# A change to a kernel

A Trainium2 kernel in Tile for eight cores. Each change is traced through the code before it is run; then its result is given, and at the end why.

## The inputs

From the reference program:

~~~python
kernel_name = 'mk_seq_postln_d1_jaxref_r8_f66fdf'
~~~

The reference program's inputs, by name, type and shape, before any split over the cores:

~~~text
L0_attn_x: bfloat16 [1, 2048, 128]
L0_attn_Wq: bfloat16 [128, 128]
L0_attn_bq: bfloat16 [128]
L0_attn_Wk: bfloat16 [128, 128]
L0_attn_bk: bfloat16 [128]
L0_attn_Wv: bfloat16 [128, 128]
L0_attn_bv: bfloat16 [128]
L0_attn_Wo: bfloat16 [128, 128]
L0_attn_bo: bfloat16 [128]
L0_ffn_router_w: bfloat16 [8, 128]
L0_ffn_expert_gate: bfloat16 [8, 128, 256]
L0_ffn_expert_up: bfloat16 [8, 128, 256]
L0_ffn_expert_down: bfloat16 [8, 256, 128]
L0_ffn_shared_gate: bfloat16 [128, 256]
L0_ffn_shared_up: bfloat16 [128, 256]
L0_ffn_shared_down: bfloat16 [256, 128]
~~~

## The kernel

This version passes the check below. Parts that the changes do not touch are left out, as marked.

~~~python
from concourse import mybir, bass
import contextlib
BF = mybir.dt.bfloat16
F32 = mybir.dt.float32
ACTF = mybir.ActivationFunctionType
OP = mybir.AluOpType
AX = mybir.AxisListType
PSUM = bass.MemoryType.PSUM
ET = mybir.EngineType
def input_shard_spec():
    return {}
def kernel(tc, ins, outs):
    nc = tc.nc
    x = ins["L0_attn_x"][0]
    out = outs[0][0]
    SC = 1.0 / (8.0 ** 0.5)
    LIM = 1.0e26
    pid = nc.sync.partition_id()
    pidt = nc.tensor.partition_id()
    pidv = nc.vector.partition_id()
    es = contextlib.ExitStack()
    with es:
        cst = es.enter_context(tc.tile_pool(name="cst", bufs=1))
        wk = es.enter_context(tc.tile_pool(name="wk", bufs=2))
        pp = es.enter_context(tc.tile_pool(name="pp", bufs=10))
        ps_m = es.enter_context(tc.tile_pool(name="ps_m", bufs=3, space=PSUM))
        ps_a = es.enter_context(tc.tile_pool(name="ps_a", bufs=1, space=PSUM))
        es_s = contextlib.ExitStack()
        ps_s = es_s.enter_context(tc.tile_pool(name="ps_s", bufs=2, space=PSUM))
        ones = cst.tile([128, 128], BF, name="ones")
        nc.gpsimd.memset(ones[:], 1.0)
        hm16 = cst.tile([128, 16], BF, name="hm16")
        nc.gpsimd.affine_select(out=hm16[:], in_=ones[:, 0:16], pattern=[[-8, 16]], compare_op=OP.is_ge,
                                fill=0.0, base=0, channel_multiplier=1)
        nc.gpsimd.affine_select(out=hm16[:], in_=hm16[:], pattern=[[8, 16]], compare_op=OP.is_ge,
                                fill=0.0, base=7, channel_multiplier=-1)
        ident = cst.tile([128, 128], BF, name="ident")
        nc.gpsimd.affine_select(out=ident[:], in_=ones[:], pattern=[[-1, 128]], compare_op=OP.is_equal,
                                fill=0.0, base=0, channel_multiplier=1)
        warm = cst.tile([128, 1], F32, name="warm")
        xd = cst.tile([128, 2, 128], BF, name="xd")
        wraw = cst.tile([128, 4, 128], BF, name="wraw")
        bcol = cst.tile([128, 4], BF, name="bcol")
        rw = cst.tile([8, 128], BF, name="rw")
        GU = cst.tile([128, 9, 512], BF, name="GU")
        DN = cst.tile([128, 9, 2, 128], BF, name="DN")
        with tc.manual_schedule(engines={ET.SP, ET.Activation}):
# ... lines 48 to 50 left out
            nc.scalar.dma_start(out=bcol[:, 1:2], in_=ins["L0_attn_bk"].rearrange("(p o) -> p o", o=1))
            nc.scalar.activation(out=warm[:], in_=ones[:, 0:1], func=ACTF.Exp)
            nc.sync.dma_start(out=xd[:, 0, :], in_=x[bass.ds((7 - pid) * 128, 128), :])
            nc.sync.dma_start(out=xd[:, 1, :], in_=x[bass.ds((8 + pid) * 128, 128), :])
# ... lines 55 to 59 left out
        def load_experts():
            nc.vector.memset(GU[:, :, 255:257], 0.0)
            nc.vector.memset(DN[:, :, 0, 0:1], 0.0)
            nc.sync.dma_start(out=GU[:, 8, 0:256], in_=ins["L0_ffn_shared_gate"][:, :])
            nc.sync.dma_start(out=GU[:, 8, 256:512], in_=ins["L0_ffn_shared_up"][:, :])
            nc.sync.dma_start(out=GU[:, 0:8, 0:256], in_=ins["L0_ffn_expert_gate"].rearrange("e d f -> d e f"))
            nc.sync.dma_start(out=GU[:, 0:8, 256:512], in_=ins["L0_ffn_expert_up"].rearrange("e d f -> d e f"))
            nc.sync.dma_start(out=DN[:, 0:8], in_=ins["L0_ffn_expert_down"].rearrange("e (p t) d -> p e t d", t=2))
            nc.sync.dma_start(out=DN[:, 8], in_=ins["L0_ffn_shared_down"].rearrange("(p t) d -> p t d", t=2))
        with tc.manual_schedule(engines={ET.PE, ET.Activation, ET.DVE, ET.Pool}):
            strip = cst.tile([128, 17], F32, name="strip")
            nc.vector.memset(strip[:, 0:8], 1.0)
            nc.vector.memset(strip[:, 8:17], 0.0)
            am = cst.tile([128, 9], BF, name="am")
            bm = cst.tile([128, 9], BF, name="bm")
            va = cst.tile([128, 7, 16, 18], BF, name="va")
            acc = ps_a.tile([128, 16, 2, 9], F32, name="acc")
            km = cst.tile([128, 2, 128], BF, name="km")
            vm = cst.tile([128, 2, 16, 9], BF, name="vm")
            kall = cst.tile([128, 8, 2, 128], BF, name="kall")
            vall = cst.tile([128, 8, 2, 144], BF, name="vallx")
            bcf = cst.tile([128, 3], F32, name="bcf")
            dum = cst.tile([128, 512], BF, name="dum")
            nc.vector.memset(dum[:], 0.0)
            hmx = cst.tile([128, 16, 128], BF, name="hmx")
            nc.vector.tensor_copy(out=hmx[:], in_=hm16[:].unsqueeze(2).broadcast_to([128, 16, 128]))
            mhalf = cst.tile([128, 1], F32, name="mhalf")
            nc.gpsimd.memset(mhalf[:], -0.5)
            nc.gpsimd.memset(vm[:, :, :, 8:9], 1.0)
            iota8 = cst.tile([128, 8], F32, name="iota8")
            R3 = cst.tile([128, 136], BF, name="R3")
            id4 = cst.tile([128, 128, 4], BF, name="id4")
            row0 = cst.tile([128, 128], BF, name="row0")
            rwp = cst.tile([128, 128], BF, name="rwp")
            bop = cst.tile([128, 128], BF, name="bop")
            id2 = cst.tile([128, 128, 2], BF, name="id2")
            identF = cst.tile([128, 128], F32, name="identF")
            def consts2():
                nc.gpsimd.tensor_copy(out=identF[:], in_=ident[:])
            def consts3():
                nc.gpsimd.affine_select(out=row0[:], in_=ones[:], pattern=[[0, 128]], compare_op=OP.is_ge, fill=0.0,
                                        base=0, channel_multiplier=-1)
                nc.gpsimd.memset(rwp[:], 0.0)
                nc.gpsimd.tensor_copy(out=rwp[0:8, :], in_=rw[:])
                nc.gpsimd.memset(bop[:], 0.0)
                nc.gpsimd.tensor_copy(out=bop[:, 0:1], in_=bcol[:, 3:4])
                nc.gpsimd.iota(iota8[:], [[1, 8]], base=0, channel_multiplier=0, allow_small_or_imprecise_dtypes=True)
                nc.gpsimd.tensor_scalar(out=R3[:, 0:128], in0=ident[:], scalar1=-1.0 / 128.0, scalar2=1.0, op0=OP.add, op1=OP.mult)
                nc.gpsimd.tensor_copy(out=id2[:], in_=ident[:].unsqueeze(2).broadcast_to([128, 128, 2]))
                nc.gpsimd.tensor_copy(out=id4[:], in_=ident[:].unsqueeze(2).broadcast_to([128, 128, 4]))
            wT = cst.tile([128, 3, 128], BF, name="wT")
            xdT = cst.tile([128, 2, 128], BF, name="xdT")
            bdq = cst.tile([128, 2, 16, 128], BF, name="bdq")
            qb = cst.tile([128, 2, 128], BF, name="qb")
            sels = {s_: nc.tensor.snap((s_ + pidt) // 8, min_val=0, max_val=1) for s_ in range(1, 8)}
            slots = {s_: nc.tensor.snap(16 - 2 * s_ - (s_ + pidt) // 8, min_val=0, max_val=15) for s_ in range(1, 8)}
            def mb(shape, dt=F32, name="fb"):
                return ps_m.tile(shape, dt, name=name, tag="m")
            def sb(shape, dt=F32, name="hb"):
                return ps_s.tile(shape, dt, name=name, tag="s")
            for s_ in (1,):
                pz = sb([128, 512])
                nc.tensor.matmul(pz[:, 0:256], dum[:, 0:128], dum[:].rearrange("p (o w) -> p o w", o=2)[:, bass.ds(sels[s_], 1), :],
                                 start=True, stop=True)
            def dummy(n, w=512):
                for _ in range(n):
                    pz = sb([128, 512])
                    nc.tensor.matmul(pz[:, 0:w], dum[:, 0:128], dum[:, 0:w], start=True, stop=True)
            def transposes(dst, srcs, alloc=mb, eng=None):
                n = len(srcs)
                pt = alloc([128, n, 128], BF, "pt")
                for i, s_ in enumerate(srcs):
                    nc.tensor.transpose(out=pt[:, i, :], in_=s_, identity=ident[:])
                (eng or nc.vector.tensor_copy)(out=dst, in_=pt[:])
            def q_proj(which, slot, alloc=mb):
                p = alloc([128, 128], F32, "pq")
                nc.tensor.matmul(p[:], wT[:, 0, :], xdT[:, slot, :], start=True, stop=True)
                nc.vector.tensor_scalar(out=qb[:, which, :], in0=p[:], scalar1=bcf[:, 0:1], scalar2=None, op0=OP.add)
            def q_bd(which, lo, hi):
                nc.vector.tensor_tensor(out=bdq[:, which, lo:hi, :], in0=qb[:, which, :].unsqueeze(1).broadcast_to([128, hi - lo, 128]),
                                        in1=hmx[:, lo:hi, :], op=OP.mult)
            es_c = contextlib.ExitStack()
            ysend = [cst.tile([128, 128], BF, name="ysendA"), cst.tile([128, 128], BF, name="ysendB")]
            every = [cst.tile([64, 8, 2, 128], BF, name="everyA"), cst.tile([64, 8, 2, 128], BF, name="everyB")]
            fsend = cst.tile([16, 2], F32, name="fsend")
            fevery = cst.tile([16, 8, 2], F32, name="fevery")
            cc = es_c.enter_context(tc.collective(replica_groups=[list(range(8))],
                                                  shared_outs=[kall[:], vall[:], every[0][:], every[1][:], fevery[:]], sems=5))
            def k_proj(w, alloc):
                p = alloc([128, 128], F32, "pk1")
                nc.tensor.matmul(p[:], wT[:, 1, :], xdT[:, w, :], start=True, stop=True)
                nc.scalar.activation(out=km[:, w, :], in_=p[:], func=ACTF.Identity, bias=bcf[:, 1:2])
            def keep(n):
                for _ in range(n):
                    nc.tensor.matmul(acc[:].rearrange("p a b c -> p (a b c)")[:, 0:128], dum[:, 0:128], dum[:, 0:128], start=True, stop=True)
            def head():
                dummy(2)
                keep(1)
                transposes(wT[:, 0:2, :], [wraw[:, 0, :], wraw[:, 1, :]], sb, nc.scalar.copy)
                nc.gpsimd.tensor_copy(out=bcf[:, 0:2], in_=bcol[:, 0:2])
                keep(2)
                transposes(xdT[:, 0:1, :], [xd[:, 0, :]], sb)
                keep(4)
                q_proj(0, 0, sb)
                k_proj(0, mb)
                q_bd(0, 0, 4)
                q_bd(0, 4, 8)
                transposes(xdT[:, 1:2, :], [xd[:, 1, :]], mb, nc.scalar.copy)
                keep(2)
                transposes(wT[:, 2:3, :], [wraw[:, 2, :]], mb, nc.scalar.copy)
                keep(5)
                k_proj(1, mb)
                p = mb([128, 128], F32, "pq")
                nc.tensor.matmul(p[:], wT[:, 0, :], xdT[:, 1, :], start=True, stop=True)
                nc.scalar.activation(out=qb[:, 1, :], in_=p[:], func=ACTF.Identity, bias=bcf[:, 0:1])
                q_bd(0, 8, 12)
                q_bd(0, 12, 16)
                QK(0, 0)
                p = mb([128, 2, 16, 8], F32, "pv")
                for w in range(2):
                    nc.tensor.matmul(p[:, w].rearrange("p h d -> p (h d)"), xdT[:, w, :], wT[:, 2, :], start=True, stop=True)
                QK(0, 1)
                cc.remote_dma_broadcast_einops(kall[:], km[:], remote_sem=cc.sems[3], repeat="R p w f -> S p R w f")
                cc.wait_inc(cc.sems[3], 16, acquire=[kall[:]])
                EXP(0, 0)
                nc.scalar.copy(out=vm[:, :, :, 0:8], in_=p[:])
                cc.remote_dma_broadcast_einops(vall[:], vm[:].rearrange("p w h d -> p w (h d)"), remote_sem=cc.sems[4], repeat="R p w f -> S p R w f")
                cc.wait_inc(cc.sems[4], 16, acquire=[vall[:]])
                EXP(0, 1)
                q_bd(1, 0, 4)
                q_bd(1, 4, 8)
                q_bd(1, 8, 12)
                q_bd(1, 12, 16)
            def masks():
                nc.vector.tensor_copy(out=am[:], in_=strip[:, bass.ds(pidv, 9)])
                nc.vector.tensor_scalar(out=bm[:], in0=am[:], scalar1=-1.0, scalar2=1.0, op0=OP.mult, op1=OP.add)
            def v_mixed():
                for c0, m, src in ((0, am, vall[:, 1:8, 0, :]), (9, bm, vall[:, 0:7, 1, :])):
                    nc.vector.tensor_tensor(out=va[:, :, :, c0:c0 + 9], in0=src.rearrange("p r (h d) -> p r h d", h=16),
                                            in1=m[:, 7:0:-1].unsqueeze(2).unsqueeze(3).broadcast_to([128, 7, 16, 9]), op=OP.mult)
            R1 = cst.tile([128, 136], BF, name="R1")
            R2 = cst.tile([128, 136], BF, name="R2")
            R4 = cst.tile([128, 8], BF, name="R4")
            R5 = cst.tile([128, 2, 136], BF, name="R5")
            rwT = cst.tile([128, 8], BF, name="rwT")
            def hilo(src, hi, lo):
                nc.vector.tensor_copy(out=hi, in_=src)
                nc.vector.tensor_tensor(out=lo, in0=src, in1=hi, op=OP.subtract)
            def prep1():
                pr = mb([128, 128], BF, "pr")
                nc.tensor.transpose(out=pr[:], in_=rwp[:], identity=ident[:])
                nc.vector.tensor_copy(out=rwT[:], in_=pr[:, 0:8])
                nc.vector.tensor_copy(out=bcf[:, 2:3], in_=bcol[:, 2:3])
            def prep2():
                pr = mb([128, 8], F32, "pr2")
                nc.tensor.matmul(pr[:], R3[:, 0:128], rwT[:], start=True, stop=True)
                hilo(pr[:], R3[:, 128:136], R4[:])
            def prep3():
                pw = mb([128, 136], F32, "pw")
                nc.tensor.matmul(pw[:], wraw[:, 3, :], R3[:], start=True, stop=False, skip_group_check=True)
                nc.tensor.matmul(pw[:, 128:136], wraw[:, 3, :], R4[:], start=False, stop=True, skip_group_check=True)
                hilo(pw[:], R1[:], R2[:])
            def prep4():
                pb = mb([128, 136], F32, "pb")
                nc.tensor.matmul(pb[:], bop[:], R3[:], start=True, stop=False, skip_group_check=True)
                nc.tensor.matmul(pb[:, 128:136], bop[:], R4[:], start=False, stop=True, skip_group_check=True)
                hilo(pb[:], R5[:, 0, :], R5[:, 1, :])
            def send(w):
                cc.remote_dma_broadcast_einops(every[w][:], ysend[w][:], remote_sem=cc.sems[w], repeat="R (p t) f -> S p R t f", sizes={"t": 2})
                cc.wait_inc(cc.sems[w], 16, acquire=[every[w][:]])
            def send_flag():
                cc.remote_dma_broadcast_einops(fevery[:], fsend[:], remote_sem=cc.sems[2], repeat="R p f -> S p R f")
                cc.wait_inc(cc.sems[2], 16, acquire=[fevery[:]])
            ov = out.rearrange("(n p t) f -> p n t f", p=64, t=2)
            def store(w):
                if w == 0:
                    nc.sync.dma_start(out=ov[:, 0:8], in_=every[0][:, ::-1])
                else:
                    nc.sync.dma_start(out=ov[:, 8:16], in_=every[1][:])
            units = []
            kf = kall[:].rearrange("p r w t -> p (r w) t")
            vf = vall[:].rearrange("p r w f -> p (r w) f")
            vmf = vm[:].rearrange("p w h d -> p w (h d)")
            def add_slot(qs, kt, vaug, diag=False):
                for u in range(2):
                    units.append((qs, kt, vaug, diag, u))
            def mixed(s_):
                add_slot(bass.ds(sels[s_], 1), kf[:, bass.ds(slots[s_], 1), :].rearrange("p o t -> p (o t)"), lambda H: va[:, 7 - s_, H, :])
            def near(w, k, diag):
                add_slot(w, km[:, k, :], lambda H: vmf[:, k, 9 * H:9 * H + 9], diag=diag)
            def far(r):
                add_slot(1, kall[:, r, 0, :], lambda H: vall[:, r, 0, 9 * H:9 * H + 9])
            near(0, 0, True)
            near(1, 1, True)
            for s_ in range(1, 8):
                mixed(s_)
            for r_ in range(8):
                far(r_)
            NU = len(units)
            sps, pts = {}, {}
            def QK(i, part=None):
                qs, kt, vaug, diag, u = units[i]
                if part is not None:
                    sps[i, part] = ps_s.tile([128, 1, 512], F32, name="sp", tag="s")
                else:
                    sps[i] = ps_s.tile([128, 2, 512], F32, name="sp", tag="s")
                for gg in range(2) if part is None else (part,):
                    h0 = 8 * u + 4 * gg
                    if isinstance(qs, int):
                        rhs = bdq[:, qs, h0:h0 + 4, :].rearrange("p h q -> p (h q)")
                    else:
                        rhs = bdq[:, qs, h0:h0 + 4, :].rearrange("p o h q -> p (o h q)")
                    dst = sps[i][:, gg, :] if part is None else sps[i, part][:, 0, :]
                    nc.tensor.matmul(dst, kt, rhs, start=True, stop=True)
            def EXP(i, part=None):
                if i not in pts:
                    pts[i] = pp.tile([128, 8, 128], BF, name="pt_", tag="p")
                pt = pts[i]
                h = slice(0, 8) if part is None else slice(4 * part, 4 * part + 4)
                src = sps[i] if part is None else sps[i, part]
                nc.scalar.activation(out=pt[:, h].rearrange("p h q -> p (h q)"), in_=src[:].rearrange("p g c -> p (g c)"),
                                     func=ACTF.Exp, scale=SC)
                if units[i][3] and part != 0:
                    nc.gpsimd.affine_select(out=pt[:], in_=pt[:], pattern=[[0, 8], [1, 128]], compare_op=OP.is_ge,
                                            fill=0.0, base=0, channel_multiplier=-1)
            opened = []
            def PV(i):
                qs, kt, vaug, diag, u = units[i]
                pt = pts.pop(i)
                for h in range(8):
                    H = 8 * u + h
                    dst = acc[:, H, qs, :] if isinstance(qs, int) else acc[:, H, :, :].rearrange("p w f -> p (w f)")
                    nc.tensor.matmul(dst, pt[:, h, :], vaug(H), start=not opened, stop=(i == NU - 1 and H == 15), skip_group_check=True)
                    opened.append(1)
            okc = cst.tile([128, 2], F32, name="okc")
            def check(w, rin):
                m = wk.tile([128, 16], F32, name="chk")
                return [lambda: nc.vector.tensor_scalar(out=m[:], in0=rin[:], scalar1=LIM, scalar2=None, op0=OP.is_le),
                        lambda: nc.vector.scalar_tensor_tensor(out=m[:], in0=rin[:], scalar=1.0 / LIM, in1=m[:], op0=OP.is_ge, op1=OP.mult),
                        lambda: nc.vector.tensor_reduce(out=okc[:, w:w + 1], in_=m[:], axis=AX.X, op=OP.add)]
            class Tail:
                pass
            def mk_tail(x_ap, dst, pool):
                T = Tail()
                def small(name, w=1, dt=F32):
                    return wk.tile([128, w], dt, name=name)
                def rstd(var, nm):
                    ve = small("ve" + nm)
                    nc.vector.tensor_scalar(out=ve[:], in0=var, scalar1=1e-5, scalar2=None, op0=OP.add)
                    rs = small("rs" + nm)
                    nc.gpsimd.tensor_tensor(out=rs[:], in0=ve[:], in1=mhalf[:], op=OP.pow)
                    return rs
                def norm():
                    num = acc[:, :, 0, :]
                    rin = small("rin", 16)
                    nc.vector.reciprocal(out=rin[:], in_=num[:, :, 8])
                    chk = check(0, rin)
                    T.at = wk.tile([128, 16, 8], BF, name="at")
                    nc.vector.tensor_tensor(out=T.at[:], in0=num[:, :, 0:8], in1=rin[:].unsqueeze(2).broadcast_to([128, 16, 8]), op=OP.mult)
                    for f in chk:
                        f()
                def att_t():
                    pT = pool.tile([128, 128], BF, name="pT", tag="m")
                    nc.tensor.transpose(out=pT[:], in_=T.at[:].rearrange("p h d -> p (h d)"), identity=ident[:])
                    T.atT = wk.tile([128, 128], BF, name="atT")
                    nc.vector.tensor_scalar(out=T.atT[:], in0=pT[:], scalar1=bcf[:, 2:3], scalar2=None, op0=OP.add)
                def pre():
                    T.py = pool.tile([128, 136], F32, name="py", tag="m")
                    nc.tensor.matmul(T.py[:], x_ap, R3[:], start=True, stop=False, skip_group_check=True)
                    nc.tensor.matmul(T.py[:, 128:136], x_ap, R4[:], start=False, stop=False, skip_group_check=True)
                def pre_bias():
                    for i in range(2):
                        nc.tensor.matmul(T.py[:], row0[:], R5[:, i, :], start=False, stop=False, skip_group_check=True)
                def proj():
                    nc.tensor.matmul(T.py[:], T.atT[:], R1[:], start=False, stop=False, skip_group_check=True)
                    nc.tensor.matmul(T.py[:], T.atT[:], R2[:], start=False, stop=True, skip_group_check=True)
                def yb():
                    T.yb = wk.tile([128, 128], BF, name="yb")
                    ysb = wk.tile([128, 136], F32, name="ysb")
                    nc.vector.tensor_copy(out=ysb[:], in_=T.py[:])
                    T.py = ysb
                    nc.vector.tensor_copy(out=T.yb[:], in_=T.py[:, 0:128])
                def route():
                    T.mx = small("mx", 8)
                    nc.vector.max(out=T.mx[:], in_=T.py[:, 128:136])
                    ix = wk.tile([128, 8], mybir.dt.uint32, name="ix")
                    nc.vector.max_index(out=ix[:], in_max=T.mx[:], in_values=T.py[:, 128:136])
                    oh = small("oh", 8, BF)
                    nc.vector.tensor_tensor(out=oh[:], in0=iota8[:], in1=ix[:, 0:1].broadcast_to([128, 8]), op=OP.is_equal)
                    T.D1 = wk.tile([128, 2, 128, 4], BF, name="D1")
                    T.oh = oh
                def d1(hf):
                    return lambda: nc.vector.tensor_tensor(out=T.D1[:, hf], in0=id4[:],
                                                           in1=T.oh[:, 4 * hf:4 * hf + 4].unsqueeze(1).broadcast_to([128, 128, 4]), op=OP.mult)
                def ln1():
                    st = small("st1", 6)
                    nc.vector.bn_stats(out=st[:], in_=T.py[:, 0:128])
                    mv = small("mv1", 2)
                    nc.vector.bn_aggr(out=mv[:], in_=st[:])
                    T.rs = rstd(mv[:, 1:2], "1")
                def ln1b():
                    c = T.c = small("c", 6)
                    nc.vector.tensor_scalar(out=c[:, 0:1], in0=T.rs[:], scalar1=0.5, scalar2=None, op0=OP.mult)
                    T.x1 = wk.tile([128, 128], F32, name="x1")
                    nc.vector.tensor_tensor(out=c[:, 1:2], in0=c[:, 0:1], in1=T.rs[:], op=OP.mult)
                    nc.vector.tensor_scalar(out=T.x1[:], in0=T.py[:, 0:128], scalar1=T.rs[:, 0:1], scalar2=None, op0=OP.mult)
                def score():
                    T.th = small("th")
                    nc.scalar.activation(out=T.th[:], in_=T.mx[:, 0:1], func=ACTF.Tanh, scale=T.c[:, 0:1])
                def score_b():
                    c = T.c
                    nc.vector.scalar_tensor_tensor(out=c[:, 5:6], in0=T.th[:], scalar=1.0, in1=c[:, 0:1], op0=OP.add, op1=OP.mult)
                    nc.vector.tensor_scalar(out=c[:, 2:3], in0=c[:, 5:6], scalar1=0.5, scalar2=None, op0=OP.mult)
                    nc.vector.tensor_tensor(out=c[:, 3:4], in0=c[:, 2:3], in1=c[:, 5:6], op=OP.mult)
                def disp(hf):
                    def f():
                        if hf == 0:
                            T.xeT = wk.tile([128, 8, 128], BF, name="xeT")
                        pe = pool.tile([128, 4, 128], BF, name="pe", tag="m")
                        for e in range(4):
                            nc.tensor.transpose(out=pe[:, e, :], in_=T.yb[:], identity=T.D1[:, hf, :, e])
                        nc.vector.tensor_copy(out=T.xeT[:, 4 * hf:4 * hf + 4, :], in_=pe[:])
                    return f
                def y_t():
                    pe = pool.tile([128, 128], BF, name="pes", tag="m")
                    nc.tensor.transpose(out=pe[:], in_=T.yb[:], identity=ident[:])
                    T.yT = wk.tile([128, 128], BF, name="yT")
                    nc.vector.tensor_copy(out=T.yT[:], in_=pe[:])
                    T.hb = wk.tile([128, 2, 256], BF, name="hb")
                T.pg = {}
                def gu_s():
                    T.pg[0] = pool.tile([128, 512], F32, name="pg", tag="m")
                    nc.tensor.matmul(T.pg[0][:], T.yT[:], GU[:, 8, :], start=True, stop=True)
                def gu_e(lo, hi):
                    def f():
                        if lo == 0:
                            T.pg[1] = pool.tile([128, 512], F32, name="pg", tag="m")
                        for e in range(lo, hi):
                            nc.tensor.matmul(T.pg[1][:], T.xeT[:, e, :], GU[:, e, :], start=(e == 0), stop=(e == 7))
                    return f
                def glu(k):
                    def f():
                        c, g, u = T.c, T.pg[k][:, 0:256], T.pg[k][:, 256:512]
                        tg = wk.tile([128, 256], F32, name="tg")
                        nc.scalar.activation(out=tg[:], in_=g, func=ACTF.Tanh, scale=c[:, 2 * k:2 * k + 1])
                        a1 = wk.tile([128, 256], F32, name="a1")
                        nc.vector.scalar_tensor_tensor(out=a1[:], in0=tg[:], scalar=1.0, in1=g, op0=OP.add, op1=OP.mult)
                        nc.vector.scalar_tensor_tensor(out=T.hb[:, k, :], in0=a1[:], scalar=c[:, 2 * k + 1:2 * k + 2], in1=u,
                                                       op0=OP.mult, op1=OP.mult)
                    return f
                def h_s(alloc=None):
                    hv = T.hb[:].rearrange("p k (f t) -> p k t f", t=2)
                    ph = (alloc or (lambda: pool.tile([128, 2, 128], BF, name="ph", tag="m")))()
                    for t in range(2):
                        nc.tensor.transpose(out=ph[:, t, :], in_=hv[:, 0, t, :], identity=ident[:])
                    T.hT = wk.tile([128, 2, 128], BF, name="hT")
                    nc.vector.tensor_copy(out=T.hT[:], in_=ph[:])
                    T.hTe = wk.tile([128, 4, 2, 2, 128], BF, name="hTe")
                def h_e(c, alloc=None, eng=None):
                    def f():
                        hv = T.hb[:].rearrange("p k (f t) -> p k t f", t=2)
                        ph = (alloc or (lambda: pool.tile([128, 2, 2, 128], BF, name="phe", tag="m")))()
                        for j in range(2):
                            e = 2 * c + j
                            for t in range(2):
                                nc.tensor.transpose(out=ph[:, j, t, :], in_=hv[:, 1, t, :], identity=T.D1[:, e // 4, :, e % 4])
                        T.late = getattr(T, "late", []) + [lambda: (eng or nc.vector.tensor_copy)(out=T.hTe[:, c], in_=ph[:])]
                        if eng is None:
                            T.late.pop()()
                    return f
                def pf(lo=0, hi=8, alloc=None):
                    def f():
                        if lo == 0:
                            T.pf = (alloc or (lambda: pool.tile([128, 128], F32, name="pf", tag="m")))()
                            for t in range(2):
                                nc.tensor.matmul(T.pf[:], T.hT[:, t, :], DN[:, 8, t, :], start=(t == 0), stop=False)
                        for e in range(lo, hi):
                            for t in range(2):
                                nc.tensor.matmul(T.pf[:], T.hTe[:, e // 2, e % 2, t, :], DN[:, e, t, :], start=False, stop=(e == 7 and t == 1))
                    return f
                def zsum():
                    T.z = wk.tile([128, 128], F32, name="z")
                    nc.vector.tensor_tensor(out=T.z[:], in0=T.pf[:], in1=T.x1[:], op=OP.add)
                def ln2():
                    st = small("st2", 6)
                    nc.vector.bn_stats(out=st[:], in_=T.z[:])
                    T.mv2 = small("mv2", 2)
                    nc.vector.bn_aggr(out=T.mv2[:], in_=st[:])
                    T.rs2 = rstd(T.mv2[:, 1:2], "2")
                def fin():
                    nc.vector.tensor_scalar(out=dst, in0=T.z[:], scalar1=T.mv2[:, 0:1], scalar2=T.rs2[:, 0:1],
                                            op0=OP.subtract, op1=OP.mult)
                for k, v in list(locals().items()):
                    if callable(v) and k != "T":
                        setattr(T, "f_" + k, v)
                return T
            preB = []
            def pre_b():
                pl = mb([128, 8], F32, "plB")
                py = mb([128, 128], F32, "pyB")
                xB = xdT[:, 1, :]
                nc.tensor.matmul(py[:], xB, R3[:, 0:128], start=True, stop=False)
                nc.tensor.matmul(pl[:], xB, R3[:, 128:136], start=True, stop=False)
                nc.tensor.matmul(pl[:], xB, R4[:], start=False, stop=False)
                for i in range(2):
                    nc.tensor.matmul(py[:], row0[:], R5[:, i, 0:128], start=False, stop=False)
                    nc.tensor.matmul(pl[:], row0[:], R5[:, i, 128:136], start=False, stop=False)
                preB.extend((pl, py))
            fill = {i: [] for i in range(NU + 2)}
            TA = mk_tail(xdT[:, 0, :], ysend[0][:], ps_m)
            fill[1] = [masks]
            fill[3] = [v_mixed, consts2, consts3]
            fill[5] = [load_experts]
            fill[9] = [prep1]
            fill[10] = [prep2]
            fill[11] = [prep3]
            fill[12] = [prep4]
            fill[15] = [TA.f_pre]
            fill[17] = [TA.f_pre_bias]
            fill[18] = [TA.f_norm]
            fill[19] = [TA.f_att_t]
            fill[20] = [TA.f_proj, TA.f_yb, TA.f_route]
            fill[21] = [TA.f_y_t, TA.f_ln1, TA.f_d1(0)]
            fill[22] = [TA.f_gu_s, TA.f_d1(1)]
            fill[23] = [TA.f_disp(0), TA.f_ln1b]
            fill[24] = [TA.f_disp(1), TA.f_score, TA.f_score_b]
            fill[25] = [TA.f_gu_e(0, 1)]
            fill[26] = [TA.f_gu_e(1, 2), TA.f_glu(0)]
            fill[27] = [TA.f_gu_e(2, 4)]
            fill[28] = [TA.f_gu_e(4, 5)]
            fill[29] = [TA.f_gu_e(5, 6)]
            fill[30] = [TA.f_gu_e(6, 8)]
            fill[31] = [TA.f_glu(1)]
            fill[32] = [pre_b]
            fill[33] = [TA.f_h_s, TA.f_h_e(0, lambda: sb([128, 2, 2, 128], BF, "pheA"))]
            pv_at = {i: i + 1 for i in range(NU)}
            pv_at.update({0: 4, 1: 5, 2: 6, 3: 7, 4: 6, 5: 7, 6: 8, 7: 8})
            head()
            for i in range(NU):
                if i:
                    EXP(i)
                if i + 1 < NU:
                    QK(i + 1)
                for j in range(NU - 1):
                    if pv_at[j] == i:
                        PV(j)
                for f in fill[i]:
                    f()
            pl, py = preB
            nc.scalar.activation(out=warm[:], in_=ones[:, 0:1], func=ACTF.Silu)
            PV(NU - 1)
            es_s.close()
            es_t = contextlib.ExitStack()
            ps_t = es_t.enter_context(tc.tile_pool(name="ps_t", bufs=1, space=PSUM))
            def bank(tag, shape, dt=F32, name="bk"):
                return ps_t.tile(shape, dt, name=name, tag=tag)
            def small(name, w=1, dt=F32):
                return wk.tile([128, w], dt, name=name + "B")
            for c, tag, eng in ((1, "c", nc.vector.tensor_copy), (2, "a", nc.scalar.copy)):
                TA.f_h_e(c, lambda: bank(tag, [128, 2, 2, 128], BF, "pheA"), eng)()
            num = acc[:, :, 1, :]
            rin = small("rin", 16)
            nc.vector.reciprocal(out=rin[:], in_=num[:, :, 8])
            at = wk.tile([128, 16, 8], BF, name="atB")
            nc.vector.tensor_tensor(out=at[:], in0=num[:, :, 0:8], in1=rin[:].unsqueeze(2).broadcast_to([128, 16, 8]), op=OP.mult)
            chk = check(1, rin)
            for f in TA.late:
                f()
            pT = bank("d", [128, 128], BF, "pTB")
            nc.tensor.transpose(out=pT[:], in_=at[:].rearrange("p h d -> p (h d)"), identity=ident[:])
            atT = wk.tile([128, 128], BF, name="atTB")
            nc.vector.tensor_scalar(out=atT[:], in0=pT[:], scalar1=bcf[:, 2:3], scalar2=None, op0=OP.add)
            chk[0]()
            chk[1]()
            TA.f_h_e(3, lambda: bank("b", [128, 2, 2, 128], BF, "pheA"), nc.scalar.copy)()
            TA.f_pf(0, 1, lambda: bank("c", [128, 128], F32, "pfA"))()
            nc.tensor.matmul(pl[:], atT[:], R1[:, 128:136], start=False, stop=False)
            nc.tensor.matmul(pl[:], atT[:], R2[:, 128:136], start=False, stop=True)
            nc.tensor.matmul(py[:], atT[:], R1[:, 0:128], start=False, stop=False)
            nc.tensor.matmul(py[:], atT[:], R2[:, 0:128], start=False, stop=True)
            TA.f_pf(1, 4)()
            yb = wk.tile([128, 128], BF, name="ybB")
# ... lines 542 to 546 left out
            ix = wk.tile([128, 8], mybir.dt.uint32, name="ixB")
# ... lines 548 to 552 left out
            D1 = [wk.tile([128, 128, 2], BF, name=f"D1B{c}") for c in range(4)]
            def dispatch_mask(c):
                nc.vector.tensor_tensor(out=D1[c][:], in0=id2[:], in1=oh[:, 2 * c:2 * c + 2].unsqueeze(1).broadcast_to([128, 128, 2]),
                                        op=OP.mult)
# ... lines 557 to 568 left out
            yT = wk.tile([128, 128], BF, name="yTB")
# ... lines 570 to 573 left out
            xeT = [wk.tile([128, 2, 128], BF, name=f"xeTB{c}") for c in range(4)]
# ... lines 575 to 583 left out
            okb = wk.tile([128, 1], BF, name="okb")
# ... lines 585 to 589 left out
            tg0 = wk.tile([128, 256], F32, name="tg0")
# ... lines 591 to 594 left out
            x1 = wk.tile([128, 128], F32, name="x1B")
# ... lines 596 to 598 left out
            hb = [wk.tile([128, 256], BF, name=f"hbB{k}") for k in range(2)]
# ... lines 600 to 604 left out
            tg1 = wk.tile([128, 256], F32, name="tg1")
# ... lines 606 to 612 left out
            hT = wk.tile([128, 2, 128], BF, name="hTB")
# ... lines 614 to 630 left out
            for c in range(4):
# ... lines 632 to 635 left out
                ht = wk.tile([128, 4, 128], BF, name=f"hTe{c}")
# ... lines 637 to 656 left out
            badf = cst.tile([1, 1], F32, name="badf")
            nc.vector.tensor_reduce(out=badf[:], in_=fevery[0:1, :, 0], axis=AX.X, op=OP.max)
            badi = cst.tile([1, 1], mybir.dt.int32, name="badi")
# ... lines 660 to 663 left out
        with tc.If(bad != 0), tc.tile_pool(name="ps_f", bufs=4, space=PSUM) as ps_f:
            xall = cst.tile([128, 16, 128], BF, name="xall")
            nc.sync.dma_start(out=xall[:], in_=x.rearrange("(n p) f -> p n f", p=128))
            xaT = cst.tile([128, 16, 128], BF, name="xaT")
            kaT = cst.tile([128, 16, 128], BF, name="kaT")
            vall = cst.tile([128, 16, 16, 8], BF, name="vall")
            with tc.For_i(0, 16, 1) as n:
                xn = cst.tile([128, 128], BF, name="xnx")
                nc.vector.tensor_copy(out=xn[:], in_=xall[:, bass.ds(n, 1), :].rearrange("p o f -> p (o f)"))
                pt = ps_f.tile([128, 128], BF, name="pt", tag="m")
                nc.tensor.transpose(out=pt[:], in_=xn[:], identity=ident[:])
                xnT = cst.tile([128, 128], BF, name="xnTx")
                nc.vector.tensor_copy(out=xnT[:], in_=pt[:])
                nc.vector.tensor_copy(out=xaT[:, bass.ds(n, 1), :].rearrange("p o f -> p (o f)"), in_=xnT[:])
                pk = ps_f.tile([128, 128], F32, name="pk", tag="m")
                nc.tensor.matmul(pk[:], wT[:, 1, :], xnT[:], start=True, stop=True)
                nc.vector.tensor_scalar(out=kaT[:, bass.ds(n, 1), :].rearrange("p o f -> p (o f)"), in0=pk[:], scalar1=bcf[:, 1:2], scalar2=None, op0=OP.add)
                pv = ps_f.tile([128, 128], F32, name="pv", tag="m")
                nc.tensor.matmul(pv[:], xnT[:], wT[:, 2, :], start=True, stop=True)
                nc.vector.tensor_copy(out=vall[:, bass.ds(n, 1)].rearrange("p o h d -> p (o h d)"), in_=pv[:])
            kidx = cst.tile([128, 2048], F32, name="kidx")
            nc.gpsimd.iota(kidx[:], [[1, 2048]], base=0, channel_multiplier=0, allow_small_or_imprecise_dtypes=True)
            qpos = cst.tile([128, 1], F32, name="qpos")
            nc.gpsimd.iota(qpos[:], [[1, 1]], base=-128, channel_multiplier=1, allow_small_or_imprecise_dtypes=True)
            mask = cst.tile([128, 2048], F32, name="mask")
            qT = cst.tile([128, 128], BF, name="qTx")
            qh = cst.tile([128, 128], BF, name="qhx")
            sx = cst.tile([128, 2048], F32, name="sx")
            px = cst.tile([128, 16, 128], BF, name="px")
            pxT = cst.tile([128, 4, 128], BF, name="pxT")
            pc = cst.tile([128, 4, 128], BF, name="pcx")
            vc = cst.tile([128, 4, 8], BF, name="vcx")
            ax = cst.tile([128, 8], F32, name="axx")
            nm = cst.tile([128, 1], F32, name="nmx")
            lx = cst.tile([128, 1], F32, name="lx")
            atx = cst.tile([128, 16, 8], BF, name="atx")
            yx = cst.tile([128, 128], BF, name="yx")
            xq = cst.tile([128, 128], BF, name="xqx")
            with tc.For_i(0, 16, 1) as qt:
                nc.vector.tensor_copy(out=xq[:], in_=xaT[:, bass.ds(qt, 1), :].rearrange("p o f -> p (o f)"))
                pq = ps_f.tile([128, 128], F32, name="pq", tag="m")
# ... lines 705 to 708 left out
                with tc.For_i(0, 16, 1) as h:
                    nc.vector.tensor_tensor(out=qh[:], in0=qT[:], in1=hm16[:, bass.ds(h, 1)].broadcast_to([128, 128]), op=OP.mult)
                    for c in range(4):
                        pS = ps_f.tile([128, 512], F32, name="pS", tag="m")
# ... lines 713 to 721 left out
                    with tc.For_i(0, 4, 1) as c:
                        pt = ps_f.tile([128, 4, 128], BF, name="pt", tag="m")
# ... lines 724 to 728 left out
                        po = ps_f.tile([128, 8], F32, name="po", tag="m")
# ... lines 730 to 733 left out
                TX = mk_tail(xq[:], yx[:], ps_f)
# ... lines 735 to 741 left out
~~~

## The check

Each version is built for the chip and then run in the instruction-level simulator with its race detector on. The run must end, and the outputs must be finite and agree with the reference within bounds. A version can fail by a data race, a semaphore race, a deadlock, NaN or inf, wrong values, a read of memory that it has not written, or a refusal by the build. The simulator fills memory that was never written with NaN and refuses most reads of bytes that still belong to an earlier tile. Tile gives a tile its slot at its first write; tiles of one tag take their slots in the order in which the code first writes them, while other ready work may be reordered; a deadlock over slots is found when the kernel is built. The race detector takes semaphore waits and drains, with what follows from them, as order. Queue order serves between TensorE's matmuls and transposes, except in the row-tile case below; on another engine it does not order a compute instruction's write after an earlier compute instruction's read, whatever the distance. It also counts as data races, when nothing orders them, two engines on one PSUM bank and 32-partition quadrant, reads included; two matmuls from different row tiles of one tiling mode into one bank and quadrant; and two Pool instructions in which different Q7 cores both read or both write the same 16 partitions, the cores being counted from each operand's start partition. A wait on an engine's compute instruction covers its earlier compute instructions. Most reads of SBUF or PSUM bytes last written under another tensor's name are refused, padding included.

## Change 1, to the kernel above

~~~diff
--- before.py
+++ after.py
@@ -75,17 +75,22 @@
             va = cst.tile([128, 7, 16, 18], BF, name="va")
             acc = ps_a.tile([128, 16, 2, 9], F32, name="acc")
             km = cst.tile([128, 2, 128], BF, name="km")
+            vq = cst.tile([128, 16, 9], BF, name="vq")
+            tri = cst.tile([128, 64], BF, name="tri")
             vm = cst.tile([128, 2, 16, 9], BF, name="vm")
             kall = cst.tile([128, 8, 2, 128], BF, name="kall")
             vall = cst.tile([128, 8, 2, 144], BF, name="vallx")
             bcf = cst.tile([128, 3], F32, name="bcf")
             dum = cst.tile([128, 512], BF, name="dum")
             nc.vector.memset(dum[:], 0.0)
-            hmx = cst.tile([128, 16, 128], BF, name="hmx")
-            nc.vector.tensor_copy(out=hmx[:], in_=hm16[:].unsqueeze(2).broadcast_to([128, 16, 128]))
+            hmx = cst.tile([128, 16, 64], BF, name="hmx")
+            nc.vector.tensor_copy(out=hmx[:], in_=hm16[:].unsqueeze(2).broadcast_to([128, 16, 64]))
             mhalf = cst.tile([128, 1], F32, name="mhalf")
             nc.gpsimd.memset(mhalf[:], -0.5)
             nc.gpsimd.memset(vm[:, :, :, 8:9], 1.0)
+            nc.gpsimd.memset(vq[:, :, 8:9], 1.0)
+            nc.gpsimd.affine_select(out=tri[:], in_=ones[:, 0:64], pattern=[[1, 64]], compare_op=OP.is_ge, fill=0.0, base=64, channel_multiplier=-1)
+            nc.gpsimd.affine_select(out=tri[0:64], in_=tri[0:64], pattern=[[1, 64]], compare_op=OP.is_ge, fill=0.0, base=0, channel_multiplier=-1)
             iota8 = cst.tile([128, 8], F32, name="iota8")
             R3 = cst.tile([128, 136], BF, name="R3")
             id4 = cst.tile([128, 128, 4], BF, name="id4")
@@ -135,9 +140,10 @@
                 p = alloc([128, 128], F32, "pq")
                 nc.tensor.matmul(p[:], wT[:, 0, :], xdT[:, slot, :], start=True, stop=True)
                 nc.vector.tensor_scalar(out=qb[:, which, :], in0=p[:], scalar1=bcf[:, 0:1], scalar2=None, op0=OP.add)
-            def q_bd(which, lo, hi):
-                nc.vector.tensor_tensor(out=bdq[:, which, lo:hi, :], in0=qb[:, which, :].unsqueeze(1).broadcast_to([128, hi - lo, 128]),
-                                        in1=hmx[:, lo:hi, :], op=OP.mult)
+            def q_bd(which, lo, q):
+                nc.vector.tensor_tensor(out=bdq[:, which, lo:lo + 8, 64 * q:64 * q + 64],
+                                        in0=qb[:, which, 64 * q:64 * q + 64].unsqueeze(1).broadcast_to([128, 8, 64]),
+                                        in1=hmx[:, lo:lo + 8, :], op=OP.mult)
             es_c = contextlib.ExitStack()
             ysend = [cst.tile([128, 128], BF, name="ysendA"), cst.tile([128, 128], BF, name="ysendB")]
             every = [cst.tile([64, 8, 2, 128], BF, name="everyA"), cst.tile([64, 8, 2, 128], BF, name="everyB")]
@@ -162,8 +168,8 @@
                 keep(4)
                 q_proj(0, 0, sb)
                 k_proj(0, mb)
-                q_bd(0, 0, 4)
-                q_bd(0, 4, 8)
+                q_bd(0, 0, 1)
+                q_bd(0, 8, 1)
                 transposes(xdT[:, 1:2, :], [xd[:, 1, :]], mb, nc.scalar.copy)
                 keep(2)
                 transposes(wT[:, 2:3, :], [wraw[:, 2, :]], mb, nc.scalar.copy)
@@ -172,8 +178,6 @@
                 p = mb([128, 128], F32, "pq")
                 nc.tensor.matmul(p[:], wT[:, 0, :], xdT[:, 1, :], start=True, stop=True)
                 nc.scalar.activation(out=qb[:, 1, :], in_=p[:], func=ACTF.Identity, bias=bcf[:, 0:1])
-                q_bd(0, 8, 12)
-                q_bd(0, 12, 16)
                 QK(0, 0)
                 p = mb([128, 2, 16, 8], F32, "pv")
                 for w in range(2):
@@ -186,10 +190,14 @@
                 cc.remote_dma_broadcast_einops(vall[:], vm[:].rearrange("p w h d -> p w (h d)"), remote_sem=cc.sems[4], repeat="R p w f -> S p R w f")
                 cc.wait_inc(cc.sems[4], 16, acquire=[vall[:]])
                 EXP(0, 1)
-                q_bd(1, 0, 4)
-                q_bd(1, 4, 8)
-                q_bd(1, 8, 12)
-                q_bd(1, 12, 16)
+                for w, q in ((1, 1), (0, 0), (1, 0)):
+                    q_bd(w, 0, q)
+                    q_bd(w, 8, q)
+            def v_first():
+                p = mb([128, 128], F32, "pv3")
+                for w in range(2):
+                    nc.tensor.matmul(p[64 * w:64 * w + 64, :], xdT[:, w, 0:64], wT[:, 2, :], start=True, stop=True)
+                nc.vector.tensor_copy(out=vq[:, :, 0:8], in_=p[:].rearrange("p (h d) -> p h d", h=16))
             def masks():
                 nc.vector.tensor_copy(out=am[:], in_=strip[:, bass.ds(pidv, 9)])
                 nc.vector.tensor_scalar(out=bm[:], in0=am[:], scalar1=-1.0, scalar2=1.0, op0=OP.mult, op1=OP.add)
@@ -245,12 +253,9 @@
                     units.append((qs, kt, vaug, diag, u))
             def mixed(s_):
                 add_slot(bass.ds(sels[s_], 1), kf[:, bass.ds(slots[s_], 1), :].rearrange("p o t -> p (o t)"), lambda H: va[:, 7 - s_, H, :])
-            def near(w, k, diag):
-                add_slot(w, km[:, k, :], lambda H: vmf[:, k, 9 * H:9 * H + 9], diag=diag)
             def far(r):
                 add_slot(1, kall[:, r, 0, :], lambda H: vall[:, r, 0, 9 * H:9 * H + 9])
-            near(0, 0, True)
-            near(1, 1, True)
+            units.extend([("late", 0), ("late", 1), ("early",)])
             for s_ in range(1, 8):
                 mixed(s_)
             for r_ in range(8):
@@ -258,39 +263,63 @@
             NU = len(units)
             sps, pts = {}, {}
             def QK(i, part=None):
-                qs, kt, vaug, diag, u = units[i]
                 if part is not None:
                     sps[i, part] = ps_s.tile([128, 1, 512], F32, name="sp", tag="s")
                 else:
                     sps[i] = ps_s.tile([128, 2, 512], F32, name="sp", tag="s")
                 for gg in range(2) if part is None else (part,):
+                    dst = sps[i][:, gg, :] if part is None else sps[i, part][:, 0, :]
+                    if units[i][0] == "late":
+                        w = units[i][1]
+                        nc.tensor.matmul(dst, km[:, w, :], bdq[:, w, 8 * gg:8 * gg + 8, 64:128], start=True, stop=True)
+                        continue
+                    if units[i][0] == "early":
+                        for w in range(2):
+                            nc.tensor.matmul(dst[64 * w:64 * w + 64], km[:, w, 0:64], bdq[:, w, 8 * gg:8 * gg + 8, 0:64], start=True, stop=True)
+                        continue
+                    qs, kt, vaug, diag, u = units[i]
                     h0 = 8 * u + 4 * gg
                     if isinstance(qs, int):
                         rhs = bdq[:, qs, h0:h0 + 4, :].rearrange("p h q -> p (h q)")
                     else:
                         rhs = bdq[:, qs, h0:h0 + 4, :].rearrange("p o h q -> p (o h q)")
-                    dst = sps[i][:, gg, :] if part is None else sps[i, part][:, 0, :]
                     nc.tensor.matmul(dst, kt, rhs, start=True, stop=True)
             def EXP(i, part=None):
                 if i not in pts:
-                    pts[i] = pp.tile([128, 8, 128], BF, name="pt_", tag="p")
+                    pts[i] = pp.tile([128, 16, 64], BF, name="pt_", tag="p")
                 pt = pts[i]
-                h = slice(0, 8) if part is None else slice(4 * part, 4 * part + 4)
+                h = slice(0, 16) if part is None else slice(8 * part, 8 * part + 8)
                 src = sps[i] if part is None else sps[i, part]
                 nc.scalar.activation(out=pt[:, h].rearrange("p h q -> p (h q)"), in_=src[:].rearrange("p g c -> p (g c)"),
                                      func=ACTF.Exp, scale=SC)
-                if units[i][3] and part != 0:
-                    nc.gpsimd.affine_select(out=pt[:], in_=pt[:], pattern=[[0, 8], [1, 128]], compare_op=OP.is_ge,
-                                            fill=0.0, base=0, channel_multiplier=-1)
-            opened = []
+                if units[i][0] == "late" and part != 0:
+                    nc.gpsimd.affine_select(out=pt[:], in_=pt[:], pattern=[[0, 16], [1, 64]], compare_op=OP.is_ge,
+                                            fill=0.0, base=64, channel_multiplier=-1)
+            def tri_mask():
+                nc.vector.tensor_tensor(out=pts[2][:], in0=pts[2][:], in1=tri[:].unsqueeze(1).broadcast_to([128, 16, 64]), op=OP.mult)
+            def clear_acc():
+                nc.tensor.matmul(acc[:].rearrange("p a b c -> p (a b c)"), dum[:, 0:128], dum[:, 0:288], start=True, stop=False, skip_group_check=True)
+            def pv_mm(dst, lhsT, rhs, stop=False):
+                nc.tensor.matmul(dst, lhsT, rhs, start=False, stop=stop, skip_group_check=True)
             def PV(i):
+                pt = pts.pop(i)
+                if units[i][0] == "late":
+                    w = units[i][1]
+                    for H in range(16):
+                        pv_mm(acc[64:128, H, w, :], pt[:, H, :], vmf[:, w, 9 * H:9 * H + 9])
+                    return
+                if units[i][0] == "early":
+                    for w in range(2):
+                        r = slice(64 * w, 64 * w + 64)
+                        for H in range(16):
+                            pv_mm(acc[0:64, H, w, :], pt[r, H, :], vq[r, H, :])
+                    return
                 qs, kt, vaug, diag, u = units[i]
-                pt = pts.pop(i)
+                ph = pt[:].rearrange("p (h a) q -> p h (a q)", a=2)
                 for h in range(8):
                     H = 8 * u + h
-                    dst = acc[:, H, qs, :] if isinstance(qs, int) else acc[:, H, :, :].rearrange("p w f -> p (w f)")
-                    nc.tensor.matmul(dst, pt[:, h, :], vaug(H), start=not opened, stop=(i == NU - 1 and H == 15), skip_group_check=True)
-                    opened.append(1)
+                    pv_mm(acc[:, H, qs, :] if isinstance(qs, int) else acc[:, H, :, :].rearrange("p w f -> p (w f)"),
+                          ph[:, h, :], vaug(H), stop=(i == NU - 1 and H == 15))
             okc = cst.tile([128, 2], F32, name="okc")
             def check(w, rin):
                 m = wk.tile([128, 16], F32, name="chk")
@@ -467,33 +496,34 @@
                 preB.extend((pl, py))
             fill = {i: [] for i in range(NU + 2)}
             TA = mk_tail(xdT[:, 0, :], ysend[0][:], ps_m)
-            fill[1] = [masks]
-            fill[3] = [v_mixed, consts2, consts3]
+            fill[1] = [v_first, masks]
+            fill[2] = [clear_acc]
+            fill[3] = [tri_mask, v_mixed, consts2, consts3]
             fill[5] = [load_experts]
-            fill[9] = [prep1]
-            fill[10] = [prep2]
-            fill[11] = [prep3]
-            fill[12] = [prep4]
-            fill[15] = [TA.f_pre]
-            fill[17] = [TA.f_pre_bias]
-            fill[18] = [TA.f_norm]
-            fill[19] = [TA.f_att_t]
-            fill[20] = [TA.f_proj, TA.f_yb, TA.f_route]
-            fill[21] = [TA.f_y_t, TA.f_ln1, TA.f_d1(0)]
-            fill[22] = [TA.f_gu_s, TA.f_d1(1)]
-            fill[23] = [TA.f_disp(0), TA.f_ln1b]
-            fill[24] = [TA.f_disp(1), TA.f_score, TA.f_score_b]
-            fill[25] = [TA.f_gu_e(0, 1)]
-            fill[26] = [TA.f_gu_e(1, 2), TA.f_glu(0)]
-            fill[27] = [TA.f_gu_e(2, 4)]
-            fill[28] = [TA.f_gu_e(4, 5)]
-            fill[29] = [TA.f_gu_e(5, 6)]
-            fill[30] = [TA.f_gu_e(6, 8)]
-            fill[31] = [TA.f_glu(1)]
-            fill[32] = [pre_b]
-            fill[33] = [TA.f_h_s, TA.f_h_e(0, lambda: sb([128, 2, 2, 128], BF, "pheA"))]
+            fill[8] = [prep1]
+            fill[9] = [prep2]
+            fill[10] = [prep3]
+            fill[11] = [prep4]
+            fill[14] = [TA.f_pre]
+            fill[16] = [TA.f_pre_bias]
+            fill[17] = [TA.f_norm]
+            fill[18] = [TA.f_att_t]
+            fill[19] = [TA.f_proj, TA.f_yb, TA.f_route]
+            fill[20] = [TA.f_y_t, TA.f_ln1, TA.f_d1(0)]
+            fill[21] = [TA.f_gu_s, TA.f_d1(1)]
+            fill[22] = [TA.f_disp(0), TA.f_ln1b]
+            fill[23] = [TA.f_disp(1), TA.f_score, TA.f_score_b]
+            fill[24] = [TA.f_gu_e(0, 1)]
+            fill[25] = [TA.f_gu_e(1, 2), TA.f_glu(0)]
+            fill[26] = [TA.f_gu_e(2, 4)]
+            fill[27] = [TA.f_gu_e(4, 5)]
+            fill[28] = [TA.f_gu_e(5, 6)]
+            fill[29] = [TA.f_gu_e(6, 8)]
+            fill[30] = [TA.f_glu(1)]
+            fill[31] = [pre_b]
+            fill[32] = [TA.f_h_s, TA.f_h_e(0, lambda: sb([128, 2, 2, 128], BF, "pheA"))]
             pv_at = {i: i + 1 for i in range(NU)}
-            pv_at.update({0: 4, 1: 5, 2: 6, 3: 7, 4: 6, 5: 7, 6: 8, 7: 8})
+            pv_at.update({0: 4, 1: 5, 2: 7, 3: 5, 4: 6, 5: 7, 6: 8})
             head()
             for i in range(NU):
                 if i:
~~~

### Trace

1. Diff in order.
   - New SBUF tiles `vq` [128,16,9] and `tri` [128,64]; `hmx` shrinks to [128,16,64].
   - Pool fills `vq[:, :, 8:9]` with 1.0 and builds `tri` by two selects.
   - `q_bd(which, lo, q)` now writes 8 heads by 64 queries of `bdq`.
   - `head()` issues `q_bd` in a new order; `v_first` is new (tag "m", writes `vq`).
   - Units: the four `near` units become two "late" units and one "early", so NU goes from 35 to 3+14+16 = 33.
   - `QK` and `PV` get late and early branches, `EXP` a late one; the pt shape becomes [128,16,64].
   - `clear_acc`, `tri_mask` and `pv_mm` are new; `opened` goes.
   - `fill` moves one trip earlier and `pv_at` changes.

2. `bdq` writers against readers. `QK(0, 0)` reads `bdq[:, 0, 0:8, 64:128]`, written by `q_bd(0, 0, 1)`. `QK(0, 1)` reads heads 8:16, written by `q_bd(0, 8, 1)`. Both are traced earlier in `head()`. `QK(1)`, in trip 0, needs w=1 and q=1, and `QK(2)`, in trip 1, needs q=0 of both w; the loop `((1, 1), (0, 0), (1, 0))` in `head()` writes all of these. Mixed units need both w, both q and all 16 heads: 2·2·2 = 8 calls are made. No element is unwritten.

3. Shapes in `QK`. Late: `km[:, w, :]` gives M=128, and the rhs is [128,8,64] = 512 columns into one 2 KiB bank `dst`. Is a 3-D rhs against a 2-D output legal? The untouched warm matmul pairs `pz[:, 0:256]` with a [128,1,256] slice in the same way, and the element counts agree. Early: M=64 into `dst[64 * w:64 * w + 64]` starts at partition 0 or 64, with K=128. The two outputs are column tiles in different quadrants, and the 128-row contraction means one row tile, so this pair does not meet in a quadrant.

4. Masks. In late, keys are 0..127 and queries 64..127: `base=64, channel_multiplier=-1` keeps 64+q-p ≥ 0, which is causal. `part != 0` makes the select for unit 0 run once, at part 1, after both halves are traced. `tri`: partitions 64..127 keep q ≥ p-64; partitions 0..63 pass the first select whole, then keep q ≥ p. Both match the two stacked 64-key blocks. `tri_mask` runs at fill[3], after `EXP(2)` in trip 2 and before `PV(2)` in trip 7, and `pts[2]` is still in the dict then.

5. `vq`. `v_first` puts `xdT[:, w, 0:64]` times `wT[:, 2, :]` on partitions 64w.., K=128 and M=64, different quadrants again. The DVE copy fills columns 0:8, the Pool memset column 8. Both are written before `PV(2)` in trip 7. `p` takes a "m" slot, freed by the copy.

6. Slots. `pt_` tiles live: trip 7 has made pts 0..7, with 0, 1, 3 and 4 popped by trips 4 to 6 (`pv_at` 0→4, 1→5, 3→5, 4→6). Ten bufs hold the rest. PSUM banks: acc 1, ps_m 3, ps_s 2×2 = 4, a total of 8, unchanged. Pool affine_select touches only SBUF.

7. Accumulation bits. `clear_acc` at trip 2 writes 288 columns on 128 partitions with `start=True`, after the `keep` dummies. It leaves zeros with bits set on every acc column. All `pv_mm` use `start=False`, so each adds to zero. Late covers rows 64:128, early rows 0:64, each for its own w. The values come out complete before norm: mixed units are 3..16, `PV(16)` is in trip 17, and `fill[17] = [TA.f_norm]` follows it in that trip.

8. `PV` early, the new operand placement.
   `r = slice(64 * w, 64 * w + 64)`, `pv_mm(acc[0:64, H, w, :], pt[r, H, :], vq[r, H, :])`.
   The contraction lies on partitions 0..63 for w=0 and 64..127 for w=1. That is K=64, so the row tile is row 0 for the first 16 matmuls and row 64 for the next 16, with M=64 at column 0 in both. Tiling mode is the same: 64 by 64.

9. Where do they write? `acc` is [128,16,2,9] fp32: 16·2·9·4 = 1152 bytes per partition, one bank. Both groups write partitions 0..63, quadrants 0 and 1 of that bank. The columns differ (H·18+w·9), but the Trainium skill's PSUM page says that two TensorE writes from different row tiles of one mode into one bank and quadrant collide, with software left to keep them apart.

10. Is there an order between them? First trips: w=0, H=0,1,2,... all in row tile 0. Last of w=0: H=15, columns 270..278. Next instruction: w=1, H=0, columns 9..17, row tile 64. Between them the loop has no instruction of any engine. Operands `pt` and `vq` were complete before H=0 of w=0, and `tri_mask` was done far earlier, so the w=1 matmul has no new producer to wait for. Could the same-tile write order help? Two TensorE matmuls on one PSUM tensor get queue order only, and queue order serves except across row tiles of one tiling mode in one bank and quadrant. No semaphore or drain stands there.

11. Might the detector skip it because matmuls start in program order? The Trainium skill's tensor engine page describes matmuls with differing row groups as running concurrently, about 4 ns apart, which is just the overlap. Start and end being monotone does not separate the accesses to the bank.

12. Neighbouring pairs. Late `PV` has K=128, so it uses all rows: a different mode from early's, and ordered by the queue among themselves. Mixed and far units likewise. `prep`, `TA` and the tail use K=128 operands. The early pair is the only row-tile split.

13. Other engines on acc: `norm` reads it on DVE and the tail on DVE and ScalarE, with Tile's bank tracking ordering these against TensorE as before. Left-out lines do not bear on the early PV.

14. Weighing: masks, slots, writers and bits close. One fault stays: 16 matmuls of row tile 0 followed directly by 16 of row tile 64 into quadrants 0 and 1 of the acc bank, with nothing ordering them. It occurs on every schedule, at `PV(2)` in trip 7, before any output could be compared. Forecast: the race detector reports a PSUM conflict between two early matmuls.

Verdict before the run: it fails with a data race (chance of passing: 5 in 100).

### Result

The version failed with a data race.

~~~text
concourse.bass_interp.WorkerRaceCondition: Worker process crashed during simulation: 1 (exit code 1), 2 (exit code 1), 3 (exit code 1), 4 (exit code 1), 5 (exit code 1), 6 (exit code 1), 7 (exit code 1), 8 (exit code 1)
Worker 1 raised bass_rust.PsumBankConflict: PSUM bank conflict (core 0): PE WRITE(acc_155) and the earlier PE WRITE(acc_155) both use PSUM bank 3, partitions 0-31, and nothing orders them: the earlier instruction is PE instruction #230 and engine PE is only synchronized with PE instructions through #126. PSUM collision: two Tensor Engine matmuls from different row tiles (stationary operands at SBUF partitions 0 and 64, tiling mode 64x64) write the same PSUM bank quadrant (partitions 0-63 and 0-63) without ordering. The PE array runs different row tiles of one tiling mode concurrently; on trn2  [cut]
Prior Instruction I-402 :  PE Matmult out=[dt.float32@acc_155_set+270:[[288, 64], [1, 9]]] in=[dt.bfloat16@vq_157_set+135:[[144, 64], [1, 9]], dt.bfloat16@pt__287_set+960:[[1024, 64], [1, 64]]] start_tensor_calc=False stop_tensor_calc=False tile_size=(64, 64) tile_position=(0, 0) ldweights=False  layer=timed_kernel
Current Instruction I-403 :  PE Matmult out=[dt.float32@acc_155_set+9:[[288, 64], [1, 9]]] in=[dt.bfloat16@vq_157_set+9216:[[144, 64], [1, 9]], dt.bfloat16@pt__287_set+65536:[[1024, 64], [1, 64]]] start_tensor_calc=False stop_tensor_calc=False tile_size=(64, 64) tile_position=(64, 0) ldweights=False  layer=timed_kernel
Prior Instruction Traceback:
File "kernel.py", line 535, in kernel
PV(j)
File "kernel.py", line 315, in PV
pv_mm(acc[0:64, H, w, :], pt[r, H, :], vq[r, H, :])
File "kernel.py", line 303, in pv_mm
nc.tensor.matmul(dst, lhsT, rhs, start=False, stop=stop, skip_group_check=True)
~~~

## Trying a fix

Steps 8 to 10 found it: I-402 is `PV(2)` with w=0, H=15 (column 270, row tile 0), I-403 is w=1, H=0 (column 9, row tile 64), unordered in bank 3. One 128-row contraction per head, with zeros in `vq` off the diagonal, removes both row tiles.

~~~diff
--- before.py
+++ after.py
@@ -76,5 +76,5 @@
             acc = ps_a.tile([128, 16, 2, 9], F32, name="acc")
             km = cst.tile([128, 2, 128], BF, name="km")
-            vq = cst.tile([128, 16, 9], BF, name="vq")
+            vq = cst.tile([128, 16, 2, 9], BF, name="vq")
             tri = cst.tile([128, 64], BF, name="tri")
             vm = cst.tile([128, 2, 16, 9], BF, name="vm")
@@ -89,5 +89,7 @@
             nc.gpsimd.memset(mhalf[:], -0.5)
             nc.gpsimd.memset(vm[:, :, :, 8:9], 1.0)
-            nc.gpsimd.memset(vq[:, :, 8:9], 1.0)
+            for w in range(2):
+                nc.vector.memset(vq[64 * w:64 * w + 64, :, 1 - w, :], 0.0)
+                nc.vector.memset(vq[64 * w:64 * w + 64, :, w, 8:9], 1.0)
             nc.gpsimd.affine_select(out=tri[:], in_=ones[:, 0:64], pattern=[[1, 64]], compare_op=OP.is_ge, fill=0.0, base=64, channel_multiplier=-1)
             nc.gpsimd.affine_select(out=tri[0:64], in_=tri[0:64], pattern=[[1, 64]], compare_op=OP.is_ge, fill=0.0, base=0, channel_multiplier=-1)
@@ -198,5 +200,7 @@
                 for w in range(2):
                     nc.tensor.matmul(p[64 * w:64 * w + 64, :], xdT[:, w, 0:64], wT[:, 2, :], start=True, stop=True)
-                nc.vector.tensor_copy(out=vq[:, :, 0:8], in_=p[:].rearrange("p (h d) -> p h d", h=16))
+                for w in range(2):
+                    nc.vector.tensor_copy(out=vq[64 * w:64 * w + 64, :, w, 0:8],
+                                          in_=p[64 * w:64 * w + 64, :].rearrange("p (h d) -> p h d", h=16))
             def masks():
                 nc.vector.tensor_copy(out=am[:], in_=strip[:, bass.ds(pidv, 9)])
@@ -310,8 +314,7 @@
                     return
                 if units[i][0] == "early":
-                    for w in range(2):
-                        r = slice(64 * w, 64 * w + 64)
-                        for H in range(16):
-                            pv_mm(acc[0:64, H, w, :], pt[r, H, :], vq[r, H, :])
+                    for H in range(16):
+                        pv_mm(acc[0:64, H, :, :].rearrange("p w f -> p (w f)"), pt[:, H, :],
+                              vq[:, H, :, :].rearrange("p w f -> p (w f)"))
                     return
                 qs, kt, vaug, diag, u = units[i]
~~~

Every write to `acc` now contracts over 128 partitions, so one row tile remains and queue order serves. The zeros keep each window's keys out of the other's nine columns, and all 18 columns of `vq` are written, by disjoint DVE instructions. `vq` grows by 288 bytes per partition, against 2048 that `hmx` gave up. The remaining risk is a fault after `PV(2)`, which the first run never reached, in the shifted `fill` schedule or the left-out tail. Chance of passing: 86 in 100.

The patched version passed the check.

The run confirms that the patched version has no race left that the detector reports, and that its outputs agree; it was not run on a chip. The patch cures the fault: the second row tile is gone, with no wait added. It gives up the two 64-row contractions per head of `PV(2)`: in each window's nine columns, half of the 128-row contraction now multiplies zeros. Moving the fill of `vq` from Pool to DVE was not tested alone. The printed code shows no other such pair.

## Why change 1 failed

The deciding rule is in the check's text: queue order serves between TensorE's matmuls and transposes, except for two matmuls from different row tiles of one tiling mode into one bank and quadrant. The Trainium skill's PSUM page leaves it to software to synchronize such writes. Before the change every matmul into `acc` contracted over 128 partitions, so one row tile held them all and queue order was enough. A chip would be harmed too: the skill page reports error 1004 for such writes from four fp32 columns up, and these have nine.

The trace in hindsight. The forecast was right; steps 8 to 10 decided it, and they hold. Step 1 is false in "NU goes from 35": the old count is 4+14+16 = 34; the new 33 is right. Step 1 also says "`fill` moves one trip earlier": only the entries from `prep1` on do, while `masks`, `v_mixed` and `load_experts` stay at 1, 3 and 5. Neither bears on the cause. The patched version keeps the masks, `clear_acc` and the new `QK` branches, so the check accepts those. Step 13 says that left-out lines do not bear on the early `PV`; nothing in the results contradicts it.

To carry over. When two matmuls contract over different partition ranges and write the same 32-partition quadrant of one PSUM bank, check whether they are different row tiles of one tiling mode. If they are, queue order does not separate them, even where their columns differ; a wait or an explicit drain between them, one common row tile, or another bank or quadrant cures it.
